# A change to a kernel

A Trainium2 kernel in raw Bass for eight cores. Each change is traced through the code before it is run; then its result is given, and at the end why.

## The inputs

The reference program's inputs, by name, type and shape, before any split over the cores:

~~~text
x: float32 [32, 128, 160]
ctx_2048: float32 [32, 128, 256]
L0_xattn_a1_wq: float32 [160, 1280]
L0_xattn_a1_wk: float32 [160, 1280]
L0_xattn_a1_wv: float32 [160, 1280]
L0_xattn_a1_wo: float32 [1280, 160]
L0_xattn_a1_bo: float32 [160]
L0_xattn_a2_wq: float32 [160, 1280]
L0_xattn_a2_wk: float32 [256, 1280]
L0_xattn_a2_wv: float32 [256, 1280]
L0_xattn_a2_wo: float32 [1280, 160]
L0_xattn_a2_bo: float32 [160]
L0_xattn_ff_w1: float32 [160, 1280]
L0_xattn_ff_b1: float32 [1280]
L0_xattn_ff_w2: float32 [640, 160]
L0_xattn_ff_b2: float32 [160]
L0_xattn_ln1_g: float32 [160]
L0_xattn_ln1_b: float32 [160]
L0_xattn_ln2_g: float32 [160]
L0_xattn_ln2_b: float32 [160]
L0_xattn_ln3_g: float32 [160]
L0_xattn_ln3_b: float32 [160]
L1_xattn_Wq: float32 [160, 160]
L1_xattn_Wk: float32 [160, 256]
L1_xattn_Wv: float32 [160, 256]
L1_xattn_Wk_ip: float32 [160, 256]
L1_xattn_Wv_ip: float32 [160, 256]
L1_xattn_Wo: float32 [160, 160]
L1_xattn_bo: float32 [160]
~~~

## The kernel

This version passes the check below. Parts that the changes do not touch are left out, as marked.

~~~python
from contextlib import ExitStack
import concourse.bass as bass
from concourse import mybir
F32 = mybir.dt.float32
F32R = mybir.dt.float32r
ACT = mybir.ActivationFunctionType
ALU = mybir.AluOpType
AX = mybir.AxisListType
CORES = 8
P = 128
B, N, C = 32 // CORES, 128, 160
T = B * N
CR = C - P
CTX = 256
KC = CTX // P
# ... lines 16 to 18 left out
FF = 4 * C
FT = FF // P
EPS = 1e-5
SCALE = float(DH) ** -0.5
VCH = 512
VCHUNKS = -(-INNER // VCH)
# ... lines 25 to 28 left out
QH = 32 // D1
Q1 = H1 // QH
W1 = B * Q1
SEGS = [(0, TEXT), (TEXT, N)]
GROUP_W = 2
OGROUPS = -(-Q1 // GROUP_W)
LAG_T, LAG_O = 3, 4
STEPS = PAIRS + LAG_O
UNITS = 2 * PAIRS
CTX_AT = 3
K_AHEAD = 2
V_LATE = {(0, 1): (0, 0), (0, 2): (0, 1), (0, 4): (1, 0), (0, 5): (1, 1), (0, 7): (2, 0), (0, 8): (2, 1), (1, 8): (2, 0), (1, 9): (2, 1)}
# ... lines 41 to 51 stand in the diff
def weight_chunks():
    order = [("k1", 0, 256), ("q1", 0, 256), ("v1", 0, 512), ("k1", 256, HALF), ("q1", 256, HALF), ("v1", 512, 1024),
             ("k1", HALF, INNER), ("q1", HALF, INNER), ("v1", 1024, INNER)]
    for name in ("k2", "v2", "q2", "w1"):
        order += [(name, 0, HALF), (name, HALF, INNER)]
# ... lines 57 to 62 left out
EARLY = 12
# ... lines 64 to 68 left out
CHUNKS_A_STEP = 2
# ... lines 70 to 72 left out
HT = T // 2
KEYS_AT = {(0, FT - 2): (2,), (0, FT - 1): (3,), (1, 0): (4,)}
# ... lines 75 to 92 left out
A_AT, B_AT = places(bank_tiles("q", "gate")), places(bank_tiles("k", "value"))
def v_slot(a, c):
    return (a + c) % 2
def build(nc, x_d, ctx_d, weights_d, rests_d, wo1, wo2, w2, b1_cols, rows, l1_kv, l1_wq, l1_wo, ident_d, mask_d, spread_d, out_d):
    es = ExitStack()
    with es:
        def sb(name, shape, dt=F32):
            return es.enter_context(nc.sbuf_tensor(name, shape, dt))
        def sem(name):
            return es.enter_context(nc.semaphore(name))
# ... lines 103 to 118 left out
        ident = sb("ident", [P, P])
        mask = sb("mask", [P, QH + 2 + Q1 * 32])
        spread = sb("spread", [P, OGROUPS, P])
# ... lines 122 to 124 left out
        head_mask, seg_mask, sum_cols = mask[:, 0:QH], mask[:, QH:QH + 2], mask[:, QH + 2:QH + 2 + Q1 * 32]
# ... lines 126 to 133 left out
        V = sb("V", [P, 2, B, VCH])
        prob = sb("prob", [P, 2, 2, T])
        pT = sb("pT", [P, 2, T])
        oT = sb("oT", [P, T])
# ... lines 138 to 140 left out
        nmx = sb("nmx", [P, 2, 2, B])
        den = sb("den", [P, 2, 2, B])
# ... lines 143 to 147 left out
        v_flat = V[:, :, :, :].rearrange("p a b n -> p (a b n)")
        hT = v_flat[:, 0:FT * T].rearrange("p (t n) -> p t n", t=FT)
        c_hi, c_lo = c_all[:, 0, :, :], c_all[:, 1, :, :]
        v_end = 2 * B * VCH
        gl = pT
        wo = [strA[:, :].rearrange("p (t n) -> p t n", n=C), strB[:, :].rearrange("p (t n) -> p t n", n=C)]
        kv_w0 = strA[:, FT * C:FT * C + 4 * C]
        kv_w = [t.rearrange("p (s n) -> p s n", s=2) for t in (kv_w0, kv_w1[:, :])]
        UNIT = Q1 * P
        kv_raw = [t[:, :, :].rearrange("p k n -> p (k n)")[:, UNIT:UNIT + 2 * C] for t in (qT, kT)]
        kv_raw += [v_flat[:, v_end - (i + 1) * 2 * C:v_end - i * 2 * C] for i in range(2)]
        assert max(B * VCH + UNIT, FT * T) <= v_end - 2 * 2 * C and UNIT + 2 * C <= 2 * T
        q_stack = [t.rearrange("p (g s d) -> p g s d", g=Q1, s=4) for t in
                   (strB[:, 2 * C:2 * C + UNIT], strB[:, 2 * C + UNIT:2 * C + 2 * UNIT], v_flat[:, B * VCH:B * VCH + UNIT],
                    staging[:, 2 * T:2 * T + UNIT])]
        k_stack = [t[:, :, :].rearrange("p k n -> p (k n)")[:, 0:UNIT].rearrange("p (g s d) -> p g s d", g=Q1, s=4)
                   for t in (qT, kT)]
        c_text, c_ip = (staging[:, i * KC * T:(i + 1) * KC * T].rearrange("p (k b n) -> p k b n", k=KC, b=B) for i in range(2))
        kT1 = staging[:, 2 * KC * T:2 * KC * T + W1 * N]
        wo3_at = 2 * KC * T + W1 * N
        wo3 = staging[:, wo3_at:wo3_at + OGROUPS * C].rearrange("p (k n) -> p k n", n=C)
        vx = [vz[:, i * H1 * 32:(i + 1) * H1 * 32] for i in range(2)]
        kbd = [split[name][i][:, k * T:(k + 1) * T] for name in ("k1", "v1") for i in range(2) for k in range(2)]
        qT1 = c_all[:, :, :, :].rearrange("p s k n -> p (s k) n")
        prob1 = prob[:, :, :, :].rearrange("p a h (q n) -> p (a h) q n", q=QH)
        wq_main = strB[:, 0:C]
        assert 2 * T + UNIT <= 2 * KC * T
# ... lines 175 to 196 stand in the diff
            sem(n) for n in ("ident_in", "ln1_in", "ln1_full", "rows_in", "const_in", "ctx_in", "wA_in", "wB_in", "kv1_in", "stored"))
        x_in = [sem(f"x_in{i}") for i in range(2)]
        stage_in = [sem(f"stage_in{i}") for i in range(SLOTS)]
        hi_done = [sem(f"hi_done{i}") for i in range(SLOTS)]
        lo_done = [sem(f"lo_done{i}") for i in range(SLOTS)]
        pool_const = sem("pool_const")
        stats_done, mv_ready, var_eps, rstd_ready, centred, scaled, ext_ready, nT_full, nhi_done, nlo_done, n_ready = (
            sem(n) for n in ("stats_done", "mv_ready", "var_eps", "rstd_ready", "centred", "scaled", "ext_ready", "nT_full",
                             "nhi_done", "nlo_done", "n_ready"))
        cT_full, chi_done, c_ready, cm_ready = (
            sem(n) for n in ("cT_full", "chi_done", "c_ready", "cm_ready"))
        a_full, b_full, a_done, b_done = (sem(n) for n in ("a_full", "b_full", "a_done", "b_done"))
        s_full, m_done, e_done, r_done, norm_done, t_full, t_done, o_full, o_done = (
            sem(n) for n in ("s_full", "m_done", "e_done", "r_done", "norm_done", "t_full", "t_done", "o_full", "o_done"))
        y_full, x_done, xb_ready = sem("y_full"), sem("x_done"), sem("xb_ready")
        xT_full, xT_done, khi_done, k_split, kT_full, kT1_done, kbd_done, v1_done = (
            sem(n) for n in ("xT_full", "xT_done", "khi_done", "k_split", "kT_full", "kT1_done", "kbd_done", "v1_done"))
        q_full, qhi_done, q_split, qT_full, qT1_done = (
            sem(n) for n in ("q_full", "qhi_done", "q_split", "qT_full", "qT1_done"))
# ... lines 216 to 221 stand in the diff
            name, part, c0, c1 = CHUNKS[i]
            k = i % SLOTS
            return staging[0:3 * CR if part == "rest" else P, k * HALF:k * HALF + c1 - c0]
        def hi_part(i):
            name, part, c0, c1 = CHUNKS[i]
# ... lines 227 to 237 left out
        def _(sp_eng):
# ... lines 239 to 258 left out
            sp_eng.dma_start(row[:, :, :], rows[2:10].unsqueeze(0).broadcast_to([P, 8, C])).then_inc(rows_in, 16)
            for i in range(LAYER_1, len(CHUNKS)):
                load(i)
                if i == CONST_AT:
                    sp_eng.dma_start(mask[:, :], mask_d).then_inc(const_in, 16)
                    sp_eng.dma_start(spread[:, :, :], spread_d).then_inc(const_in, 16)
# ... lines 265 to 269 left out
            sp_eng.dma_start(wo[0][:, 0:FT, :], w2.rearrange("(t p) n -> p t n", p=P)).then_inc(wA_in, 16)
# ... lines 271 to 273 left out
            sp_eng.dma_start(wo3, l1_wo.rearrange("k p n -> p k n")).then_inc(wo3_in, 16)
# ... lines 275 to 277 left out
            for b in range(B):
                sp_eng.wait_ge(x3_done, b + 1)
# ... lines 280 to 282 left out
        def _(pool):
# ... lines 284 to 297 left out
            def root(k):
                n, b0, b1 = PARTS[k]
                pool.wait_ge(mv_ready, B * n + b1)
                pool.tensor_tensor(rstd[:, 0, b0:b1], mv[:, b0:b1, 1], eps_t[:, b0:b1], ALU.add).then_inc(var_eps, 1)
                pool.wait_ge(var_eps, k + 1)
                pool.tensor_tensor(rstd[:, 1, b0:b1], rstd[:, 0, b0:b1], minus_half[:, b0:b1], ALU.pow).then_inc(rstd_ready, 1)
            def residual(f):
# ... lines 305 to 310 left out
                pool.tensor_tensor(xb[:, :, :], xc[:, :, :],
                                   row[:, 4 + f, :].unsqueeze(1).broadcast_to([P, B, C]), ALU.add).then_inc(xb_ready, 1)
            def normalise(u):
                for hh in range(2):
                    pool.wait_ge(r_done, 2 * u + hh + 1)
                    v = prob[:, u % 2, hh, :].rearrange("p (b n) -> p b n", b=B)
                    pool.tensor_tensor(v, v, rden[:, u % 2, hh, :].unsqueeze(2).broadcast_to([P, B, N]),
                                       ALU.mult).then_inc(norm_done, 1)
# ... lines 319 to 350 left out
            def key_halves(b):
                if b % 2 == 0:
                    pool.wait_ge(a_done, A_AT["kv", b] + 1)
                else:
                    pool.wait_ge(b_done, B_AT["kv", b] + 1)
                if b >= K_STACKS:
                    pool.wait_ge(kT_full, (Q1 * (b - K_STACKS + 1) - 1) // QGROUP + 1)
                k = kv_raw[b][:, 0:C].rearrange("p (g d) -> p g d", g=Q1).unsqueeze(2).broadcast_to([P, Q1, 2, 32])
                stack = k_stack[b % K_STACKS]
                pool.tensor_tensor(stack[:, :, 0:4:2, :].bitcast(F32R), k,
                                   zero.unsqueeze(2).unsqueeze(3).broadcast_to([P, Q1, 2, 32]), ALU.add).then_inc(khi_done, 1)
                pool.wait_ge(khi_done, b + 1)
                pool.tensor_tensor(stack[:, :, 1:4:2, :], k, stack[:, :, 0:4:2, :], ALU.subtract).then_inc(k_split, 1)
            def value_parts(b):
                pool.wait_ge(vx_zero, 1)
                if b >= 2:
                    pool.wait_ge(av1_full, Q1 * (b - 1))
                for first in range(GROUP_W):
                    count = len(range(first, Q1, GROUP_W))
                    v = kv_raw[b][:, C:2 * C].rearrange("p (g h d) -> p g h d", h=QH, d=D1)[:, first::GROUP_W]
                    for sg in range(2):
                        to = vx[b % 2].rearrange("p (g h r) -> p g h r", h=QH, r=32)[:, first::GROUP_W]
                        r0 = (2 * first + sg) * D1
                        last = pool.tensor_tensor(to[:, :, :, r0:r0 + D1], v,
                                                  seg_mask[:, sg:sg + 1].unsqueeze(2).unsqueeze(3).broadcast_to([P, count, QH, D1]),
                                                  ALU.mult)
                last.then_inc(v1_done, 1)
            def block_keys(w):
                pool.wait_ge(kT1_done, w // QGROUP + 1)
                if w >= KBD_SLOTS:
                    pool.wait_ge(s1_full, w - KBD_SLOTS + 1)
                pool.tensor_tensor(kbd[w % KBD_SLOTS].rearrange("p (h n) -> p h n", h=QH),
                                   kT1[:, w * N:(w + 1) * N].unsqueeze(1).broadcast_to([P, QH, N]),
                                   head_mask.unsqueeze(2).broadcast_to([P, QH, N]), ALU.mult).then_inc(kbd_done, 1)
# ... lines 385 to 390 left out
                key_halves(b)
            pool.wait_ge(const_in, 16 * 3)
            for w in range(KBD_SLOTS):
                block_keys(w)
                if w == 1:
# ... lines 396 to 405 stand in the diff
                act.wait_ge(stage_in[i % SLOTS], 16 * (i // SLOTS + 1))
                nc.scalar.activation(hi_part(i), slot(i), ACT.Copy).then_inc(hi_done[i % SLOTS], 1)
            def norm_halves(k):
                n, b0, b1 = PARTS[k]
                t = slice(b0 * N, b1 * N)
                act.wait_ge(nT_full, 2 * k + 1)
                nc.scalar.activation(n_hi[:, t], norm_banks[k][0][:, t], ACT.Copy).then_inc(nhi_done, 1)
                act.wait_ge(nT_full, 2 * k + 2)
                nc.scalar.activation(n_rest[0:3 * CR, t], norm_banks[k][1][0:3 * CR, t], ACT.Copy).then_inc(nhi_done, 1)
            def v_copy_a(a, c, j):
                n = min(VCH, INNER - c * VCH)
                act.wait_ge(a_full, A_AT["v", a, c, j] + 1)
                nc.scalar.activation(V[:, v_slot(a, c), 2 * j, 0:n], pA[:, 0:n], ACT.Copy).then_inc(a_done, 1)
            def q_copy(a, p):
                act.wait_ge(a_full, A_AT["q", a, p] + 1)
                if a * PAIRS + p >= 2:
                    act.wait_ge(s_full, 2 * (a * PAIRS + p - 1))
                nc.scalar.activation(qT[:, p % 2, :], pA[:, :], ACT.Copy, scale=SCALE).then_inc(a_done, 1)
            def t_copies(a, p):
                u = a * PAIRS + p
                for hh in range(2):
# ... lines 427 to 431 left out
                    nc.scalar.activation(pT[:, hh, :], pT_[:, :], ACT.Copy).then_inc(t_done, 1)
            def exps(a, p):
                u = a * PAIRS + p
                for hh in range(2):
# ... lines 436 to 438 left out
                    for b in range(B):
                        last = nc.scalar.activation(prob[:, u % 2, hh, b * N:(b + 1) * N], pS[hh][:, b * N:(b + 1) * N],
                                                    ACT.Exp, bias=nmx[:, u % 2, hh, b:b + 1],
                                                    accum_out=den[:, u % 2, hh, b:b + 1])
                    last.then_inc(e_done, 1)
            def kv_copy(b):
                if b % 2 == 0:
                    act.wait_ge(a_full, A_AT["kv", b] + 1)
                else:
                    act.wait_ge(b_full, B_AT["kv", b] + 1)
                bank = (pA, pB)[b % 2]
                nc.scalar.activation(kv_raw[b][:, 0:C], bank[:, 0:C], ACT.Copy, scale=SCALE1)
                nc.scalar.activation(kv_raw[b][:, C:2 * C], bank[:, C:2 * C],
                                     ACT.Copy).then_inc((a_done, b_done)[b % 2], 1)
            nc.scalar.dma_start(ident[:, :], ident_d).then_inc(ident_in, 16)
            nc.scalar.dma_start(ln1[:, :], rows[0:2].rearrange("r c -> (r c)").unsqueeze(0)).then_inc(ln1_in, 16)
# ... lines 455 to 463 left out
            for a in range(2):
                if a == 1:
                    for c, j in ((0, 0), (0, 1), (1, 0), (1, 1)):
# ... lines 467 to 469 left out
                        act.wait_ge(b_full, B_AT["v", 1, c, j] + 1)
                        nc.scalar.activation(V[:, v_slot(1, c), 2 * j + 1, :], pB[:, :], ACT.Copy).then_inc(b_done, 1)
                for s in range(STEPS):
# ... lines 473 to 477 left out
                    if a == 0 and s == CTX_AT:
                        for kc in range(KC):
                            act.wait_ge(cT_full, kc + 1)
                            nc.scalar.activation(c_hi[:, kc, :], pY[kc][:, :], ACT.Copy).then_inc(chi_done, 1)
# ... lines 482 to 487 left out
            def key_copy(j):
                act.wait_ge(kT_full, j + 1)
                nc.scalar.activation(kT1[:, j * T:(j + 1) * T], pS[j % 2][:, :], ACT.Copy).then_inc(kT1_done, 1)
            nc.scalar.activation(warm[:, 1:2], warm[:, 0:1], ACT.Gelu)
            def gate(h, t):
                k = h * FT + t
                act.wait_ge(a_full, A_AT["gate", h, t] + 1)
                if k == 0:
                    act.wait_ge(const_in, 16 * 3)
                if k >= 2:
                    act.wait_ge(b_done, B_AT["value", (k - 2) // FT, (k - 2) % FT] + 1)
                nc.scalar.activation(gl[:, k % 2, 0:HT], pA[:, 0:HT], ACT.Gelu, bias=b1c[:, FT + t:FT + t + 1]).then_inc(a_done, 1)
                for j in KEYS_AT.get((h, t), ()):
                    key_copy(j)
            def input_copies(i):
                act.wait_ge(xT_full, i + 1)
                t = slice(i * HT, (i + 1) * HT)
                nc.scalar.activation(xT[:, t], x_banks[i][:, 0:HT], ACT.Copy)
                nc.scalar.activation(xTr[:, t], x_banks[i][0:CR, HT:T], ACT.Copy).then_inc(xT_done, 1)
# ... lines 507 to 516 stand in the diff
                kv_copy(b)
            norm_halves(2)
            key_copy(0)
            for t in range(FT):
                gate(0, t)
# ... lines 522 to 524 left out
            for t in range(FT):
                gate(1, t)
                if t == 0:
                    input_copies(0)
                if t == 1:
                    for b in range(2):
                        query_high(b)
# ... lines 532 to 561 stand in the diff
                return nc.tensor.matmul(out, l, r, start=start, stop=stop, skip_group_check=True)
            waited = set()
            def weights_ready(name, cols):
                for i, (n, _, c0, c1) in enumerate(CHUNKS):
                    if n == name and c0 < cols.stop and cols.start < c1 and i not in waited:
                        waited.add(i)
                        pe.wait_ge(lo_done[i % SLOTS], i // SLOTS + 1)
            def terms(name, cols, toks, by_token):
                if name in ("k2", "v2"):
                    hi, lo = split[name]
                    pairs = [(w[:, kc, cols], c[:, kc, toks]) for kc in range(KC)
                             for w, c in ((hi, c_hi), (hi, c_lo), (lo, c_hi))]
                else:
                    hi, lo, rest = split[name]
                    pairs = [(hi[:, cols], n_hi[:, toks]), (lo[:, cols], n_hi[:, toks]), (hi[:, cols], n_lo[:, toks]),
                             (rest[:, cols], n_rest[0:3 * CR, toks])]
                return [(t, w) if by_token else (w, t) for w, t in pairs]
            def product(out, passes, norm):
                for i, (l, r) in enumerate(passes):
# ... lines 581 to 587 left out
                    last = mm(out, l, r, i == 0, i == len(passes) - 1)
                return last
            def into_a(i, name, cols, toks=slice(0, T), by_token=False, n=T, norm=None):
                weights_ready(name, cols)
                if i > 0:
                    pe.wait_ge(a_done, i)
                product(pA[:, 0:n], terms(name, cols, toks, by_token), norm).then_inc(a_full, 1)
            def into_b(i, name, cols, toks=slice(0, T), by_token=False, n=T, norm=None):
                weights_ready(name, cols)
                if i > 0:
                    pe.wait_ge(b_done, i)
                product(pB[:, 0:n], terms(name, cols, toks, by_token), norm).then_inc(b_full, 1)
# ... lines 600 to 627 left out
            def scores(a, p):
                u = a * PAIRS + p
                pe.wait_ge(a_done, A_AT["q", a, p] + 1)
                pe.wait_ge(b_done, B_AT["k", a, p] + 1)
# ... lines 632 to 640 left out
            def weigh(a, p):
# ... lines 642 to 645 left out
                pe.wait_ge(a_done, A_AT["v", a, p // 4, 1] + 1)
                pe.wait_ge(b_done, B_AT["v", a, p // 4, 1] + 1)
# ... lines 648 to 666 left out
            def keys_values(b, kc):
# ... lines 668 to 671 left out
                bank, done, full, at = (pA, a_done, a_full, A_AT) if b % 2 == 0 else (pB, b_done, b_full, B_AT)
                if kc == 0:
                    pe.wait_ge(done, at["kv", b])
# ... lines 675 to 678 left out
            def key_transposes(j):
# ... lines 680 to 683 left out
                pe.wait_ge(k_split, (QGROUP * j + QGROUP - 1) // Q1 + 1)
# ... lines 685 to 690 left out
            for i in range(WARM_UP):
                nc.tensor.transpose(pS0[:, 0:P], ident[:, :], ident[:, :])
                if i == ROW_AT:
                    pe.wait_ge(pool_const, 4)
                    pe.wait_ge(ln1_in, 16)
                    mm(pS1[:, 0:2 * C], ones[:, :], ln1[:, :], True, True).then_inc(ln1_full, 1)
# ... lines 697 to 741 left out
            def feed_forward(h, t):
                toks = slice(h * HT, (h + 1) * HT)
                if t < FT:
                    into_a(A_AT["gate", h, t], "w1", slice(FF + t * P, FF + (t + 1) * P), toks, n=HT,
                           norm=2 + h if t == 0 else None)
                    into_b(B_AT["value", h, t], "w1", slice(t * P, (t + 1) * P), toks, n=HT)
                for j in KEYS_AT.get((h, t), ()):
                    key_transposes(j)
                if t >= 1:
                    pe.wait_ge(b_done, B_AT["value", h, t - 1] + 1)
                    pe.wait_ge(n_ready, len(PARTS))
                    for b in range(2 * h, 2 * h + 2):
                        last = mm(yout(b), hT[:, t - 1, b * N:(b + 1) * N], wo[0][:, t - 1, :],
                                  t == 1 and b % 2 == 0, t == FT)
                    if t == FT:
# ... lines 757 to 764 stand in the diff
                    last = nc.tensor.transpose(x_banks[i][0:CR, (2 + k) * N:(3 + k) * N], xc[:, 2 * i + k, P:C], ident[:, :])
                last.then_inc(xT_full, 1)
            def queries(b):
                if b % 2 == 0:
                    pe.wait_ge(xT_done, b // 2 + 1)
                if b == 0:
                    pe.wait_ge(kT1_done, GROUPS)
                    pe.wait_ge(wB_in, 16 * 3)
                t = slice(b * N, (b + 1) * N)
                mm(q_at[b], xT[:, t], wq_main, b < 3, False)
# ... lines 775 to 783 stand in the diff
                    last = nc.tensor.transpose(qT_at[j][:, k * N:(k + 1) * N], q_stack[b][:, g, :, :].rearrange("p s d -> p (s d)"),
# ... lines 785 to 798 stand in the diff
            norm_transposes(2)
            key_transposes(0)
            for t in range(FT + 1):
                feed_forward(0, t)
# ... lines 803 to 805 left out
            for t in range(FT):
                feed_forward(1, t)
# ... lines 808 to 812 left out
                if t == 2:
                    query_transposes(0)
                if t == 3:
                    for w in range(2):
# ... lines 817 to 883 stand in the diff
                dve.wait_ge(hi_done[i % SLOTS], i // SLOTS + 1)
                lo, raw, hi = lo_operands(i)
                nc.vector.tensor_tensor(lo, raw, hi, ALU.subtract).then_inc(lo_done[i % SLOTS], 1)
            def high(i):
                dve.wait_ge(stage_in[i % SLOTS], 16 * (i // SLOTS + 1))
                if CHUNKS[i][0] == "w1" and CHUNKS[i - 1][0] != "w1":
                    dve.wait_ge(a_full, A_AT["q", 0, PAIRS - 1] + 1)
# ... lines 891 to 900 left out
            def norm_row(i):
                return pS1[:, i * C:(i + 1) * C] if i < 2 else row[:, i - 2, :]
            def norm_centre(k):
                n, b0, b1 = PARTS[k]
                for b in range(b0, b1):
                    dve.wait_ge(mv_ready, B * n + b + 1)
                    nc.vector.scalar_tensor_tensor(out=n_ext[:, b, 0:C], in0=xc[:, b, :], scalar=mv[:, b, 0:1],
                                                   in1=norm_row(2 * n), op0=ALU.subtract, op1=ALU.mult).then_inc(centred, 1)
            def norm_scale(k):
                n, b0, b1 = PARTS[k]
                dve.wait_ge(rstd_ready, k + 1)
                for b in range(b0, b1):
                    dve.wait_ge(centred, B * n + b + 1)
                    nc.vector.scalar_tensor_tensor(out=n_ext[:, b, 0:C], in0=n_ext[:, b, 0:C], scalar=rstd[:, 1, b:b + 1],
                                                   in1=norm_row(2 * n + 1), op0=ALU.mult, op1=ALU.add).then_inc(scaled, 1)
                    if b % 2 == 1:
                        dve.wait_ge(scaled, B * n + b + 1)
                        nc.vector.tensor_copy(n_ext[:, b - 1:b + 1, C:C + 2 * CR].rearrange("p b (s c) -> p b s c", s=2),
                                              n_ext[:, b - 1:b + 1, P:C].unsqueeze(2).broadcast_to([P, 2, 2, CR])).then_inc(
# ... lines 920 to 929 left out
            def v_copy_b(a, c, j):
                n = min(VCH, INNER - c * VCH)
                dve.wait_ge(b_full, B_AT["v", a, c, j] + 1)
                nc.vector.tensor_copy(V[:, v_slot(a, c), 2 * j + 1, 0:n], pB[:, 0:n]).then_inc(b_done, 1)
            def v_copies(a, c, j):
                n = min(VCH, INNER - c * VCH)
                dve.wait_ge(a_full, A_AT["v", a, c, j] + 1)
                nc.vector.tensor_copy(V[:, v_slot(a, c), 2 * j, 0:n], pA[:, 0:n]).then_inc(a_done, 1)
                v_copy_b(a, c, j)
            def k_copy(a, p):
                dve.wait_ge(b_full, B_AT["k", a, p] + 1)
                if a * PAIRS + p >= 2:
                    dve.wait_ge(s_full, 2 * (a * PAIRS + p - 1))
                nc.vector.tensor_copy(kT[:, p % 2, :], pB[:, :]).then_inc(b_done, 1)
# ... lines 944 to 949 left out
            def reciprocals(a, p):
                u = a * PAIRS + p
                for hh in range(2):
# ... lines 953 to 955 left out
                    nc.vector.reciprocal(rden[:, u % 2, hh, :], den[:, u % 2, hh, :]).then_inc(r_done, 1)
            def t_copy(a, p, hh):
# ... lines 958 to 961 left out
                nc.vector.tensor_copy(pT[:, hh, :], pT_[:, :]).then_inc(t_done, 1)
            def o_copy(a, p):
                dve.wait_ge(o_full, a * PAIRS + p + 1)
                nc.vector.tensor_copy(oT[:, :], pO[:, :]).then_inc(o_done, 1)
# ... lines 966 to 983 left out
            def split_chunks(s):
                first = EARLY + (s - 1) * CHUNKS_A_STEP
# ... lines 986 to 1029 left out
            def hidden(h, t):
                k = h * FT + t
                dve.wait_ge(b_full, B_AT["value", h, t] + 1)
                dve.wait_ge(a_done, A_AT["gate", h, t] + 1)
                nc.vector.scalar_tensor_tensor(out=hT[:, t, h * HT:(h + 1) * HT], in0=pB[:, 0:HT], scalar=b1c[:, t:t + 1],
                                               in1=gl[:, k % 2, 0:HT], op0=ALU.add, op1=ALU.mult).then_inc(b_done, 1)
            def query_lows(b):
                dve.wait_ge(qhi_done, 2 * (b // 2) + 2 if b >= 2 else b + 1)
# ... lines 1038 to 1074 stand in the diff
                nc.vector.tensor_tensor(xc[:, b, :], y1, xb[:, b, :], ALU.add).then_inc(x3_done, 1)
            dve.wait_ge(const_in, 16 * 3)
            for t in range(FT):
                hidden(0, t)
                if t == 0:
                    norm_lows(3)
            add_residual(2, [0])
            for t in range(FT):
                hidden(1, t)
# ... lines 1084 to 1107 stand in the diff
    from concourse.bass_utils import run_bass_kernel_spmd as run
    def f(name):
        return np.asarray(inputs[name])
    a = {"x": f("x"), "ctx": f("ctx_2048"), "wo1": f("L0_xattn_a1_wo"), "wo2": f("L0_xattn_a2_wo"), "w2": f("L0_xattn_ff_w2"),
         "b1_cols": f("L0_xattn_ff_b1").reshape(2 * FT, P).T}
# ... lines 1113 to 1121 left out
    kv = [np.concatenate([f(f"L1_xattn_Wk{s}").T, f(f"L1_xattn_Wv{s}").T], axis=1).reshape(KC, P, 2 * C) for s in ("", "_ip")]
    a["l1_kv"] = np.concatenate(kv, axis=2)
    a["l1_wq"] = f("L1_xattn_Wq").T
    heads_wo = f("L1_xattn_Wo").T.reshape(Q1, QH, D1, C)
    wo3 = np.zeros((OGROUPS, QH, GROUP_W, 2, D1, C), np.float32)
    for g in range(Q1):
        wo3[g // GROUP_W, :, g % GROUP_W] = heads_wo[g][:, None]
    a["l1_wo"] = wo3.reshape(OGROUPS, P, C)
    heads = np.arange(P)[:, None] % 32 // D1 == np.arange(QH)[None, :]
    text = np.arange(P)[:, None] < TEXT
    sums = np.zeros((P, Q1, 32), bool)
    sums[:, 0, 2 * Q1:] = True
    spread = np.zeros((QH, 32, OGROUPS, QH, GROUP_W, 2, D1), np.float32)
    for g in range(Q1):
        for sg in range(2):
            sums[:, g, 2 * g + sg] = (text if sg == 0 else ~text)[:, 0]
            for h in range(QH):
                spread[h, 2 * g + sg, g // GROUP_W, h, g % GROUP_W, sg] = 1.0
    a["mask"] = np.concatenate([heads, text, ~text, sums.reshape(P, Q1 * 32)], axis=1).astype(np.float32)
    a["spread"] = spread.reshape(P, OGROUPS, P)
    a["ident"] = np.eye(P, dtype=np.float32)
# ... lines 1143 to 1155 left out
~~~

## The check

Each version is built for the chip and then run in the instruction-level simulator with its race detector on. The run must end, and the outputs must be finite and agree with the reference within bounds. A version can fail by a data race, a semaphore race, a deadlock, NaN or inf, wrong values, a read of memory that it has not written, or a refusal by the build. The simulator fills memory that was never written with NaN and refuses most reads of bytes that still belong to an earlier tile.

## Change 1, to the kernel above

~~~diff
--- before.py
+++ after.py
@@ -41,11 +41,12 @@
 FILL_AT = STEPS - 2
 KV_AT = {PAIRS + 2: 0, PAIRS + 3: 1}
 WARM_UP, ROW_AT = 24, 2
-LAG1_T, LAG1_V = 2, 4
+ROUNDS = W1 // 2
+LAG1_T, LAG1_V = 2, 3
+SPLIT_ROUNDS = tuple(r for r in range(ROUNDS) if (2 * r + 1) % Q1 == 0)
 QGROUP = VCH // P
 GROUPS = W1 // QGROUP
 KBD_SLOTS = 8
-QUERY_AT = {4: 2, 6: 3}
 K_STACKS = 2
 HALF = INNER // 2
 SLOTS = 8
@@ -175,22 +176,28 @@
         xT = staging[:, 0:T]
         xTr = staging[0:CR, T:2 * T]
         oT1 = v_flat[:, 0:2 * OGROUPS * N].rearrange("p (b k n) -> p b k n", b=2, k=OGROUPS)
-        rden1 = v_flat[:, 2 * OGROUPS * N:2 * OGROUPS * N + N]
-        o_raw = v_flat[:, 2 * OGROUPS * N + N:2 * OGROUPS * N + N + OGROUPS * N]
-        pA, pB, pS0, pS1, pT_, pO, pY0, pY1 = (es.enter_context(nc.psum_tensor(n, [P, 512], F32)) for n in
-                                               ("pA", "pB", "pS0", "pS1", "pT_", "pO", "pY0", "pY1"))
+        o_at, r_at = 2 * OGROUPS * N, 2 * OGROUPS * N + (OGROUPS + 1) * N
+        o_raw, sums_raw = v_flat[:, o_at:o_at + OGROUPS * N], v_flat[:, o_at + OGROUPS * N:r_at]
+        rden1, r1_raw = v_flat[:, r_at:r_at + N], v_flat[:, r_at + N:r_at + N + OGROUPS * N]
+        odd_at = B * VCH + UNIT
+        pT_pairs = [[pT[:, 0, :], pT[:, 1, :]], [oT[:, :], v_flat[:, odd_at:odd_at + T]]]
+        assert r_at + N + OGROUPS * N <= B * VCH and odd_at + T <= v_end - 2 * 2 * C
+        pAB, pS01 = (es.enter_context(nc.psum_tensor(n, [P, 1024], F32)) for n in ("pAB", "pS01"))
+        pA, pB, pS0, pS1 = (pair[:, i * 512:(i + 1) * 512] for pair in (pAB, pS01) for i in range(2))
+        pT_, pO, pY0, pY1 = (es.enter_context(nc.psum_tensor(n, [P, 512], F32)) for n in ("pT_", "pO", "pY0", "pY1"))
+        pairs = [pS01, pAB]
         pS = [pS0, pS1]
         pY = [pY0, pY1]
         norm_banks = [(pT_, pO)] * 3 + [(pY0, pY1)]
-        x_banks = [pT_, pA]
+        x_banks = [pT_, pY1]
         q_at = [pS0[:, 0:C], pS1[:, 0:C], pY1[:, 0:C], pY1[:, C:2 * C]]
         pT1 = [pT_, pY0]
-        qT_at = [pY0 if j < 2 else pB for j in range(GROUPS)]
-        y1 = pA[:, 0:C]
-        o1 = [bank[:, 0:OGROUPS * N] for bank in (pO, pY1)]
-        sums1 = [bank[:, OGROUPS * N:OGROUPS * N + N] for bank in (pO, pY1)]
-        r1 = pA[:, 0:OGROUPS * N]
+        qT_at = [pY0 if j < 2 else pY1 for j in range(GROUPS)]
+        y1 = pY1[:, 0:C]
+        o1, sums1 = pO[:, 0:OGROUPS * N], pO[:, OGROUPS * N:OGROUPS * N + N]
+        r1 = pY1[:, 0:OGROUPS * N]
         r1_last = [bank[:, 0:N] for bank in (pB, pT_, pY0)]
+        tops = [t[:, :, :, :].rearrange("p a h b -> p (a h b)").rearrange("p (s h) -> p s h", s=2) for t in (nmx, den)]
         def yout(b):
             return pY[b // 2][:, (b % 2) * C:(b % 2) * C + C]
         ident_in, ln1_in, ln1_full, rows_in, const_in, ctx_in, wA_in, wB_in, kv1_in, stored = (
@@ -216,6 +223,7 @@
         s1_full, mx1_done, sub1_done, e1_done, t1_full, t1_done, av1_full, r1_done, r1_full, o_copied, o1_done, vx_zero = (
             sem(n) for n in ("s1_full", "mx1_done", "sub1_done", "e1_done", "t1_full", "t1_done", "av1_full", "r1_done",
                              "r1_full", "o_copied", "o1_done", "vx_zero"))
+        r1_copied, last_done = sem("r1_copied"), sem("last_done")
         y1_full, x3_done, wo3_in = sem("y1_full"), sem("x3_done"), sem("wo3_in")
         block = es.enter_context(nc.Block())
         def slot(i):
@@ -396,10 +404,19 @@
                     value_parts(0)
             value_parts(1)
             residual(3)
+            def attended(b):
+                pool.wait_ge(r1_copied, b + 1)
+                if b >= 2:
+                    pool.wait_ge(y1_full, b - 1)
+                pool.tensor_tensor(oT1[:, b % 2, :, :].rearrange("p k n -> p (k n)"), o_raw, r1_raw, ALU.mult).then_inc(o1_done, 1)
             for w in range(KBD_SLOTS, W1):
                 block_keys(w)
-                if w in (Q1 + LAG1_V + KBD_SLOTS - 1, W1 - 1):
-                    value_parts(2 if w < W1 - 1 else 3)
+                if w == W1 - 5:
+                    value_parts(2)
+            attended(0)
+            value_parts(3)
+            for b in range(1, B - 1):
+                attended(b)
         @block.scalar
         def _(act):
             def high(i):
@@ -507,10 +524,10 @@
             def query_copy(j):
                 act.wait_ge(qT_full, j + 1)
                 if j >= 4:
-                    act.wait_ge(s1_full, QGROUP * (j - 3))
+                    act.wait_ge(s1_full, QGROUP)
                 nc.scalar.activation(qT1[:, j % 4, :], qT_at[j][:, :], ACT.Copy).then_inc(qT1_done, 1)
             def query_high(b):
-                act.wait_ge(q_full, b + 1)
+                act.wait_ge(q_full, b + 1 if b < 2 else B)
                 q = q_at[b].rearrange("p (g d) -> p g d", g=Q1).unsqueeze(2).broadcast_to([P, Q1, 2, 32])
                 nc.scalar.activation(q_stack[b][:, :, 0:2, :].bitcast(F32R), q, ACT.Copy).then_inc(qhi_done, 1)
             for b in range(len(KV_AT), B):
@@ -532,30 +549,47 @@
                 if t == 2:
                     query_copy(0)
             nc.scalar.activation(warm[:, 1:2], warm[:, 0:1], ACT.Exp)
-            for s in range(W1 + LAG1_V + 2):
-                w = s - LAG1_T
-                if 0 <= w < W1:
+            def turned_copies(r):
+                for i in range(2):
+                    w = 2 * r + i
                     act.wait_ge(t1_full, w + 1)
-                    if w >= 2:
-                        act.wait_ge(av1_full, w - 1)
-                    nc.scalar.activation(pT[:, w % 2, :], pT1[w % 2][:, :], ACT.Copy).then_inc(t1_done, 1)
-                w = s
-                if w < W1:
-                    act.wait_ge(sub1_done, w + 1)
-                    nc.scalar.activation(prob1[:, w % 4, :, :], prob1[:, w % 4, :, :], ACT.Exp).then_inc(e1_done, 1)
-                if s == 1:
+                    if r >= 2:
+                        act.wait_ge(av1_full, w - 3)
+                    nc.scalar.activation(pT_pairs[r % 2][i], pT1[i][:, :], ACT.Copy).then_inc(t1_done, 1)
+            def window_exps(r):
+                act.wait_ge(sub1_done, r + 1)
+                both = prob1[:, 2 * (r % 2):2 * (r % 2) + 2, :, :]
+                nc.scalar.activation(both, both, ACT.Exp).then_inc(e1_done, 1)
+            def attended_copy(b):
+                act.wait_ge(av1_full, Q1 * (b + 1))
+                if b >= 1:
+                    act.wait_ge(o1_done, b)
+                if b < B - 1:
+                    nc.scalar.activation(v_flat[:, o_at:r_at], pO[:, :], ACT.Copy).then_inc(o_copied, 1)
+                else:
+                    act.wait_ge(r1_done, B)
+                    nc.scalar.activation(o_raw, o1, ACT.Copy).then_inc(o_copied, 1)
+            def spread_copy(b):
+                act.wait_ge(r1_full, b + 1)
+                nc.scalar.activation(r1_raw, r1, ACT.Copy).then_inc(r1_copied, 1)
+            query_copy(1)
+            for r in range(ROUNDS + LAG1_V):
+                if r == 1:
                     input_copies(1)
-                if s == 3:
+                if r in (5, 8, 10):
+                    attended_copy((5, 8, 10).index(r))
+                if 0 <= r - LAG1_T < ROUNDS:
+                    turned_copies(r - LAG1_T)
+                if r == 2:
                     for b in range(2, B):
                         query_high(b)
-                if s < W1 and s % QGROUP == 1 and s // QGROUP + 1 < GROUPS:
-                    query_copy(s // QGROUP + 1)
-                b, at = divmod(s - (Q1 - 1) - LAG1_V - 1, Q1)
-                if at == 0 and 0 <= b < B:
-                    act.wait_ge(r1_done, b + 1)
-                    if b >= 1:
-                        act.wait_ge(o1_done, b)
-                    nc.scalar.activation(o_raw, o1[b % 2], ACT.Copy).then_inc(o_copied, 1)
+                if r in (6, 9, 11):
+                    spread_copy((6, 9, 11).index(r))
+                if r < ROUNDS:
+                    window_exps(r)
+                if 3 <= r < 6:
+                    query_copy(r - 1)
+            attended_copy(B - 1)
         @block.tensor
         def _(pe):
             def mm(out, l, r, start, stop):
@@ -757,8 +791,6 @@
                         last.then_inc(y_full, 1)
             def input_transposes(i):
                 pe.wait_ge(x_done, 3 + i)
-                if i == 1:
-                    pe.wait_ge(a_done, len(A_AT))
                 for k in range(2):
                     nc.tensor.transpose(x_banks[i][:, k * N:(k + 1) * N], xc[:, 2 * i + k, 0:P], ident[:, :])
                 for k in range(2):
@@ -775,9 +807,7 @@
                 mm(q_at[b], xTr[:, t], rest1[:, :], False, b != 2).then_inc(q_full, 1)
             def query_transposes(j):
                 pe.wait_ge(q_split, (QGROUP * j + QGROUP - 1) // Q1 + 1)
-                if j == 2:
-                    pe.wait_ge(b_done, len(B_AT))
-                elif j > 0:
+                if j > 0:
                     pe.wait_ge(qT1_done, j)
                 for k in range(QGROUP):
                     b, g = divmod(QGROUP * j + k, Q1)
@@ -785,14 +815,67 @@
                                                ident[:, :])
                 last.then_inc(qT_full, 1)
             def window_scores(w):
+                r = w // 2
                 pe.wait_ge(kbd_done, w + 1)
                 pe.wait_ge(qT1_done, w // QGROUP + 1)
-                if w < 2:
+                if r == 0:
                     pe.wait_ge(q_split, w + 1)
+                elif r == 1:
+                    pe.wait_ge(a_done, len(A_AT))
+                    pe.wait_ge(b_done, len(B_AT))
                 else:
-                    pe.wait_ge(sub1_done, w - 1)
-                mm(pS[w % 2][:, :], qT1[:, w // QGROUP % 4, w % QGROUP * N:(w % QGROUP + 1) * N], kbd[w % KBD_SLOTS],
-                   True, True).then_inc(s1_full, 1)
+                    pe.wait_ge(sub1_done, r - 1)
+                mm(pairs[r % 2][:, w % 2 * 512:w % 2 * 512 + 512], qT1[:, w // QGROUP % 4, w % QGROUP * N:(w % QGROUP + 1) * N],
+                   kbd[w % KBD_SLOTS], True, True).then_inc(s1_full, 1)
+            def window_transposes(r):
+                pe.wait_ge(e1_done, r + 1)
+                for i in range(2):
+                    w = 2 * r + i
+                    if w == 1:
+                        pe.wait_ge(qT1_done, 2)
+                    if r >= 1:
+                        pe.wait_ge(t1_done, w - 1)
+                    for h in range(QH):
+                        last = nc.tensor.transpose(pT1[i][:, h * N:(h + 1) * N], prob1[:, w % 4, h, :], ident[:, :])
+                    last.then_inc(t1_full, 1)
+            def window_values(w):
+                b, g = divmod(w, Q1)
+                k, first = divmod(g, GROUP_W)
+                pe.wait_ge(t1_done, w + 1)
+                pe.wait_ge(v1_done, b + 1)
+                if g == 0 and b >= 1:
+                    pe.wait_ge(o_copied, b)
+                for h in range(QH):
+                    z = (g * QH + h) * 32
+                    mm(o1[32 * h:32 * h + 32, k * N:(k + 1) * N], vx[b % 2][:, z:z + 32],
+                       pT_pairs[w // 2 % 2][w % 2][:, h * N:(h + 1) * N], g == 0, first == GROUP_W - 1)
+                for h in range(QH):
+                    last = mm(sums1[32 * h:32 * h + 32, :], sum_cols[:, g * 32:g * 32 + 32],
+                              pT_pairs[w // 2 % 2][w % 2][:, h * N:(h + 1) * N], False, g == Q1 - 1)
+                last.then_inc(av1_full, 1)
+            def spread_sums(b):
+                pe.wait_ge(r1_done, b + 1)
+                if b >= 1:
+                    pe.wait_ge(x3_done, b)
+                else:
+                    pe.wait_ge(qT1_done, GROUPS)
+                for k in range(OGROUPS):
+                    if b == B - 1:
+                        mm(r1_last[k], spread[:, k, :], rden1, True, True).then_inc(r1_full, 1)
+                    else:
+                        last = mm(r1[:, k * N:(k + 1) * N], spread[:, k, :], rden1, True, True)
+                if b < B - 1:
+                    last.then_inc(r1_full, 1)
+            def y1_product(b):
+                if b == 0:
+                    pe.wait_ge(wo3_in, 16)
+                if b < B - 1:
+                    pe.wait_ge(o1_done, b + 1)
+                for k in range(OGROUPS):
+                    if b == B - 1:
+                        pe.wait_ge(last_done, k + 1)
+                    last = mm(y1, oT1[:, b % 2, k, :], wo3[:, k, :], k == 0, k == OGROUPS - 1)
+                last.then_inc(y1_full, 1)
             for b in range(len(KV_AT), B):
                 for kc in range(KC):
                     keys_values(b, kc)
@@ -817,67 +900,32 @@
                         window_scores(w)
                 if t == 4:
                     query_transposes(1)
-            for s in range(W1 + LAG1_V + 3):
-                if 2 <= s < W1:
-                    window_scores(s)
-                if 1 < s < W1 and s % QGROUP == 1 and s // QGROUP + 1 < GROUPS:
-                    query_transposes(s // QGROUP + 1)
-                if s == 0:
-                    feed_forward(1, FT)
-                if s == 2:
+            feed_forward(1, FT)
+            for r in range(1, ROUNDS + LAG1_V):
+                if r == 2:
                     input_transposes(1)
-                if s == 3:
+                if r < ROUNDS:
+                    for i in range(2):
+                        window_scores(2 * r + i)
+                if r - LAG1_V in SPLIT_ROUNDS:
+                    window_values(2 * (r - LAG1_V))
+                if 0 <= r - LAG1_T < ROUNDS:
+                    window_transposes(r - LAG1_T)
+                if r == 2:
                     for b in range(2, B):
                         queries(b)
-                w = s - LAG1_T
-                if 0 <= w < W1:
-                    pe.wait_ge(e1_done, w + 1)
-                    if w == 1:
-                        pe.wait_ge(qT1_done, 2)
-                    if w >= 2:
-                        pe.wait_ge(t1_done, w - 1)
-                    for h in range(QH):
-                        last = nc.tensor.transpose(pT1[w % 2][:, h * N:(h + 1) * N], prob1[:, w % 4, h, :], ident[:, :])
-                    last.then_inc(t1_full, 1)
-                w = s - LAG1_V
-                if 0 <= w < W1:
-                    b, g = divmod(w, Q1)
-                    k, first = divmod(g, GROUP_W)
-                    pe.wait_ge(t1_done, w + 1)
-                    pe.wait_ge(v1_done, b + 1)
-                    if g == 0:
-                        if b >= 2:
-                            pe.wait_ge(o1_done, b - 1)
-                        if b == 1:
-                            pe.wait_ge(q_split, B)
-                    for h in range(QH):
-                        z = (g * QH + h) * 32
-                        mm(o1[b % 2][32 * h:32 * h + 32, k * N:(k + 1) * N], vx[b % 2][:, z:z + 32],
-                           pT[:, w % 2, h * N:(h + 1) * N], g == 0, first == GROUP_W - 1)
-                    for h in range(QH):
-                        last = mm(sums1[b % 2][32 * h:32 * h + 32, :], sum_cols[:, g * 32:g * 32 + 32],
-                                  pT[:, w % 2, h * N:(h + 1) * N], False, g == Q1 - 1)
-                    last.then_inc(av1_full, 1)
-                b, at = divmod(s - (Q1 - 1) - LAG1_V - 1, Q1)
-                if at == 0 and 0 <= b < B:
-                    pe.wait_ge(r1_done, b + 1)
-                    if b >= 1:
-                        pe.wait_ge(x3_done, b)
-                    for k in range(OGROUPS):
-                        if b == B - 1:
-                            mm(r1_last[k], spread[:, k, :], rden1, True, True).then_inc(r1_full, 1)
-                        else:
-                            last = mm(r1[:, k * N:(k + 1) * N], spread[:, k, :], rden1, True, True)
-                    if b < B - 1:
-                        last.then_inc(r1_full, 1)
-                b, at = divmod(s - (Q1 - 1) - LAG1_V - 3, Q1)
-                if at == 0 and 0 <= b < B:
-                    if b == 0:
-                        pe.wait_ge(wo3_in, 16)
-                    for k in range(OGROUPS):
-                        pe.wait_ge(o1_done, b + 1 + (k if b == B - 1 else 0))
-                        last = mm(y1, oT1[:, b % 2, k, :], wo3[:, k, :], k == 0, k == OGROUPS - 1)
-                    last.then_inc(y1_full, 1)
+                if 3 <= r < 6:
+                    query_transposes(r - 1)
+                if r in (6, 9, 11):
+                    spread_sums((6, 9, 11).index(r))
+                if r in (7, 10):
+                    y1_product((7, 10).index(r))
+                if 0 <= r - LAG1_V < ROUNDS:
+                    for i in range(r - LAG1_V in SPLIT_ROUNDS, 2):
+                        window_values(2 * (r - LAG1_V) + i)
+            y1_product(B - 2)
+            spread_sums(B - 1)
+            y1_product(B - 1)
         @block.vector
         def _(dve):
             def low(i):
@@ -1038,37 +1086,34 @@
                 q = q_at[b].rearrange("p (g d) -> p g d", g=Q1).unsqueeze(2).broadcast_to([P, Q1, 2, 32])
                 stack = q_stack[b]
                 nc.vector.tensor_tensor(stack[:, :, 2:4, :], q, stack[:, :, 0:2, :], ALU.subtract).then_inc(q_split, 1)
-            def shift(w):
-                sc = pS[w % 2][:, :].rearrange("p (h n) -> p h n", h=QH)
-                top = nmx[:, w % 2, :, :]
-                dve.wait_ge(s1_full, w + 1)
+            def shift(r):
+                sc = pairs[r % 2][:, :].rearrange("p (h n) -> p h n", n=N)
+                to = prob1[:, 2 * (r % 2):2 * (r % 2) + 2, :, :].rearrange("p w h n -> p (w h) n")
+                top = tops[r % 2]
+                dve.wait_ge(s1_full, 2 * r + 2)
                 for sg, (s0, s1) in enumerate(SEGS):
                     nc.vector.tensor_reduce(top[:, sg, :], sc[:, :, s0:s1], AX.X, ALU.max, negate=True).then_inc(mx1_done, 1)
-                if w >= 4:
-                    dve.wait_ge(t1_full, w - 3)
+                if r >= 2:
+                    dve.wait_ge(t1_full, 2 * r - 2)
                 for sg, (s0, s1) in enumerate(SEGS):
-                    dve.wait_ge(mx1_done, 2 * w + sg + 1)
-                    last = nc.vector.tensor_tensor(prob1[:, w % 4, :, s0:s1], sc[:, :, s0:s1],
-                                                   top[:, sg, :].unsqueeze(2).broadcast_to([P, QH, s1 - s0]), ALU.add)
+                    dve.wait_ge(mx1_done, 2 * r + sg + 1)
+                    last = nc.vector.tensor_tensor(to[:, :, s0:s1], sc[:, :, s0:s1],
+                                                   top[:, sg, :].unsqueeze(2).broadcast_to([P, 2 * QH, s1 - s0]), ALU.add)
                 last.then_inc(sub1_done, 1)
             def sums_inverted(b):
-                dve.wait_ge(av1_full, Q1 * (b + 1))
+                if b < B - 1:
+                    dve.wait_ge(o_copied, b + 1)
+                else:
+                    dve.wait_ge(av1_full, W1)
                 if b >= 1:
                     dve.wait_ge(r1_full, b)
-                nc.vector.reciprocal(rden1, sums1[b % 2]).then_inc(r1_done, 1)
-            def attended(b):
-                dve.wait_ge(o_copied, b + 1)
-                if b >= 2:
-                    dve.wait_ge(y1_full, b - 1)
-                if b < B - 1:
-                    dve.wait_ge(r1_full, b + 1)
-                    nc.vector.tensor_tensor(oT1[:, b % 2, :, :].rearrange("p k n -> p (k n)"), o_raw, r1,
-                                            ALU.mult).then_inc(o1_done, 1)
-                else:
-                    for k in range(OGROUPS):
-                        dve.wait_ge(r1_full, b + 1 + k)
-                        nc.vector.tensor_tensor(oT1[:, b % 2, k, :], o_raw[:, k * N:(k + 1) * N], r1_last[k],
-                                                ALU.mult).then_inc(o1_done, 1)
+                nc.vector.reciprocal(rden1, sums_raw if b < B - 1 else sums1).then_inc(r1_done, 1)
+            def attended_last():
+                dve.wait_ge(o_copied, B)
+                for k in range(OGROUPS):
+                    dve.wait_ge(r1_full, B + k)
+                    nc.vector.tensor_tensor(oT1[:, (B - 1) % 2, k, :], o_raw[:, k * N:(k + 1) * N], r1_last[k],
+                                            ALU.mult).then_inc(last_done, 1)
             def result(b):
                 dve.wait_ge(xb_ready, 4)
                 dve.wait_ge(y1_full, b + 1)
@@ -1084,24 +1129,22 @@
                 if t == 1:
                     for b in range(2):
                         query_lows(b)
-                if t == 3:
-                    shift(0)
-            shift(1)
+            shift(0)
             add_residual(2, [1])
-            for s in range(W1 + LAG1_V + 4):
-                if 2 <= s < W1:
-                    shift(s)
-                if s in QUERY_AT:
-                    query_lows(QUERY_AT[s])
-                b, at = divmod(s - (Q1 - 1) - LAG1_V, Q1)
-                if at == 0 and 0 <= b < B:
-                    sums_inverted(b)
-                b, at = divmod(s - (Q1 - 1) - LAG1_V - 2, Q1)
-                if at == 0 and 0 <= b < B:
-                    attended(b)
-                b, at = divmod(s - (Q1 - 1) - LAG1_V - 4, Q1)
-                if at == 0 and 0 <= b < B:
-                    result(b)
+            for r in range(1, ROUNDS + LAG1_V):
+                if r < ROUNDS:
+                    shift(r)
+                if r == 2:
+                    for b in range(2, B):
+                        query_lows(b)
+                if r in (5, 8, 10):
+                    sums_inverted((5, 8, 10).index(r))
+                if r in (7, 10):
+                    result((7, 10).index(r))
+            result(B - 2)
+            sums_inverted(B - 1)
+            attended_last()
+            result(B - 1)
 def kernel(**inputs):
     import numpy as np
     import concourse.bacc as bacc
~~~

### Trace

1. The diff, hunk by hunk.
 - Constants: `ROUNDS`, `LAG1_V = 3`, `SPLIT_ROUNDS`; `QUERY_AT` goes.
 - Buffers: `sums_raw`, `r1_raw`, `pT_pairs`; PSUM pairs `pAB`, `pS01`. `x_banks[1]`, `qT_at[2:]`, `y1` and `r1` move to pY1; `o1` and `sums1` become pO alone; `tops` is new.
 - Semaphores: `r1_copied`, `last_done`.
 - Pool: `attended(b)`, and the `value_parts(2)` and `value_parts(3)` places.
 - ACT: the `query_copy` and `query_high` waits; rounds with `turned_copies`, `window_exps`, `attended_copy`, `spread_copy`.
 - PE: waits dropped from `input_transposes` and `query_transposes`; `window_scores` by pairs; new round helpers and loop.
 - DVE: `shift(r)` over two windows, `sums_inverted`, `attended_last`, new loop.

2. Constants. `kv_raw[b][:, 0:C]` split into Q1 groups of 32 gives Q1 = 5. Hence W1 = 20, ROUNDS = 10, QGROUP = 4, GROUPS = 5, and OGROUPS = 3. `SPLIT_ROUNDS` is (2, 7), whose windows are 4|5 and 14|15. The loops run r up to 12.

3. Space. v_end is 4096. `oT1` is 0..768, `o_raw` 768..1152, `sums_raw` 1152..1280, `rden1` 1280..1408, `r1_raw` 1408..1792, below 2048. `odd_at` is 2688 and its block ends at 3200, below 3456. hT ends at 2560 and `q_stack[2]` at 2688, so the odd pT block overlaps neither. PSUM takes 2+2+4 = 8 banks. Both conditions of the new assert hold.

4. Can `shift(r)` read one pair while PE writes it? It waits `s1_full >= 2*r + 2`, and PE reuses the pair after `sub1_done >= r - 1`. For r = 2 that is shift(0) finished. For r = 1, pAB needs `a_done` and `b_done` complete. Each matmul still writes one 512-column bank. Each tensor_tensor has one PSUM input. `top` is ordered by `mx1_done` 2r+1 and 2r+2. This closes.

5. prob1 and pT reuse. shift(2) writes windows 0 and 1 of `prob1` after `t1_full >= 2`. `turned_copies(2)` with w = 4 needs `av1_full >= 1`, and w = 5 needs 2: the earlier users of those buffers. `pT_pairs[0]` is also `gl`; before the first transposes PE passes `feed_forward(1, FT)`, which waits on the last `b_done`. Closes.

6. pO has one copy now. `window_values(5)` waits `o_copied >= 1`; ACT's `attended_copy(0)` at r = 5 waits `av1_full >= 5`, reached by `window_values(4)`, which PE issues early at r = 5. Its `t1_done >= 5` comes from ACT at r = 4. At b = 3, window 14 goes first at r = 10, then window 15 waits for `o_copied` 3. `attended_copy(2)` needs `o1_done` 2: `spread_sums(1)` at r = 9, `spread_copy(1)` at r = 9, then Pool's `attended(1)`. No cycle appears. Pool reads only SBUF in `attended`, which is legal for an engine without PSUM access.

7. pY1, in order of use. In the second feed-forward half it holds yout(2) and yout(3), then `x_banks[1]`. `input_transposes(1)` waits `x_done >= 4`, after `add_residual(2, [1])`. ACT copies it in `input_copies(1)`, raising `xT_done` to 2. `queries(2)` waits `xT_done >= 2` and then writes columns 0..160; `queries(3)` writes 160..320. `query_high(2)` waits `q_full >= B`, so ACT does not read the bank under query 3. `query_lows` waits `qhi_done >= 4`, so DVE and ACT are apart. Closes to this point.

8. The next writer of pY1 is `query_transposes(2)` at PE r = 3, through `qT_at = [pY0 if j < 2 else pY1 ...]`. Is it ordered after every read of the queries there? Its first wait is `pe.wait_ge(q_split, (QGROUP * j + QGROUP - 1) // Q1 + 1)`: (8 + 3) // 5 + 1 = 3. `q_split` rises once per `query_lows`, in the order 0, 1, 2, 3. Value 3 therefore says that `query_lows(2)` is finished. It says nothing of `query_lows(3)`, which reads `q_at[3]`, pY1 columns 160..320.
 The four transposes write columns 0..512 of pY1; k = 1 covers 128..256 and k = 2 covers 256..384, across those very columns.

9. Could another wait order it? The second wait is `qT1_done >= 2`, met by ACT's `query_copy(1)` before its round loop. Earlier at PE r = 3, `window_scores(6)` and `(7)` ask for `sub1_done >= 2`, which is shift(1), and `kbd_done` up to 8. `window_transposes(1)` asks for `e1_done >= 2` and `t1_done` up to 2, from ACT rounds 1 and 2 before `query_high(2)`.
 DVE runs shift(2) and then `query_lows(2)` and `query_lows(3)` in its r = 2. No PE wait up to this point reaches past `q_split` 3. `window_scores(8)` comes later, and its `sub1_done >= 3` reaches only shift(2). The removed `j == 2` wait on `b_done` belonged to bank pB and would not have covered this read either. The old `if b == 1: pe.wait_ge(q_split, B)`, which kept pY1's new writer behind the last query read, is gone.

10. Consequence. When `query_lows(2)` raises `q_split` to 3, PE may write pY1 while DVE reads query 3 from the same bank and columns. The Trainium skill's PSUM page says that two engines on one bank and quadrant collide, with wrong reads, and that the hardware does not arbitrate. The read and the write are unordered, so this is a write-after-read race.

11. Remaining places. `query_transposes(3)` asks for `q_split` 15 // 5 + 1 = 4, too late for j = 2. `query_copy(4)` reuses qT1 slot 0 after `s1_full >= 4`, which covers windows 0..3. `spread_sums(0)` waits `qT1_done >= 5` before r1 overwrites pY1. `y1_product(0)` follows `o1_done` 1, hence `r1_copied`. `spread_sums(1)` follows `x3_done` 1. The last spread uses pB, pT_ and pY0, idle after round 9; its `r1_full` values 4, 5, 6 match `B + k`. `last_done` is counted by DVE alone. All close.

12. Weighing. No deadlock, legality or space fault was found. The fault met is step 8: `query_transposes(2)` writes pY1 with only three of the four query reads proven done. DVE issues the fourth read directly after the increment that releases PE, so an overlap is likely, and the missing order is there on every schedule. The forecast is a data race on pY1 between PE's transposes and `query_lows(3)`.

Verdict before the run: it fails with a data race (chance of passing: 5 in 100).

### Result

The version failed with a data race.

~~~text
PsumBankConflict: PSUM bank conflict (core 0): PE WRITE(pY1) and the earlier DVE READ(pY1) both use PSUM bank 7, partitions 0-31, and nothing orders them: the earlier instruction is DVE instruction #269 and engine PE is only synchronized with DVE instructions through #268.
Prior Instruction I-3667 : DVE TensorTensor wait:S[qhi_done]>=4 out=[dt.float32@staging_set+1088:[[5120, 128], [128, 5], [1, 64]]] in=[dt.float32@pY1_set+160:[[512, 128], [32, 5], [0, 2], [1, 32]], dt.float32@staging_set+1024:[[5120, 128], [128, 5], [1, 64]]] op=AluOpType.subtract  update:S[q_split]++1
Current Instruction I-2657 :  PE Matmult wait:S[qT1_done]>=2 out=[dt.float32@pY1_set:[[512, 128], [1, 128]]] in=[dt.float32@ident_set:[[128, 128], [1, 128]], dt.float32@strB_set+1344:[[1600, 128], [1, 128]]] start_tensor_calc=True stop_tensor_calc=True is_transpose=True tile_size=(128, 128) tile_position=(0, 0) 
~~~

## Trying a fix

Steps 8 to 10 found it. `q_at[3]` starts at pY1 column 160, so DVE #269 is `query_lows(3)`; PE knows only #268, `query_lows(2)`. The PE Matmult waiting `qT1_done >= 2` is `query_transposes(2)`. It must wait for `q_split` B at the first pY1 transpose.

~~~diff
--- before.py
+++ after.py
@@ -807,5 +807,5 @@
                 mm(q_at[b], xTr[:, t], rest1[:, :], False, b != 2).then_inc(q_full, 1)
             def query_transposes(j):
-                pe.wait_ge(q_split, (QGROUP * j + QGROUP - 1) // Q1 + 1)
+                pe.wait_ge(q_split, (QGROUP * j + QGROUP - 1) // Q1 + 1 if j < 2 else B)
                 if j > 0:
                     pe.wait_ge(qT1_done, j)
~~~

`q_split` 4 puts all four DVE query reads, and through `qhi_done` 4 the ACT reads, before the first pY1 transpose. `query_lows(3)` needs only shift(2) and the queries, which PE issues at r = 2, so the longer wait adds no cycle. Transposes 3 and 4 already waited for 4. The remaining risk is a second fault, in the later pY1 and pO handovers or in left-out lines, that the first one hid; the recount of those handovers closes. Chance of passing: 84 in 100.

The patched version passed the check.

The run confirms that the longer wait orders all four query reads before the first transpose into pY1, in the simulator; the patched version was not run on a chip. It cures the fault. The text before the run names the needs of `query_lows(3)` too narrowly: it also waits for `qhi_done` 4, which ACT's `query_high(3)` gives in its r = 2. That needs only PE work issued before `query_transposes(2)`, so there is still no cycle. Only j = 2 changes, since j = 3 and 4 already waited for 4. Given up is the overlap of `query_transposes(2)` with `query_lows(3)`. A wait for B in the PE loop just before `query_transposes(2)` would also do.

## Why change 1 failed

The waits before a PSUM write have to cover every earlier access by another engine to the bank and the 32-partition quadrants that it writes, as well as the writer's own inputs. Here the query reads and the transposes cover all four quadrants. The count in `query_transposes` covers only the query stacks being read. Before the change, `qT_at[2]` was pB, guarded by `b_done`, and PE waited `q_split` for B before the first value matmul of b = 1, which wrote `o1[1]` in pY1.

A chip could be harmed too: the Trainium skill's PSUM page has a TensorE write and a VectorE read in one bank and quadrant at the same time raise an error and mostly corrupt the read (not run).

The trace in hindsight. Steps 8 and 9 decided it: the `q_split` count of 3, and the search that found no other PE wait reaching `query_lows(3)`. Step 10 named the bank rule that the check reports.

Step 11 is wrong in one detail: "pB, pT_ and pY0, idle after round 9" does not hold for pT_ and pY0. `window_transposes(9)` is issued in round 11 and writes them, and `turned_copies(9)` reads them there. `spread_sums(B - 1)` is still ordered, through `r1_done` 4, `av1_full` 20 and `t1_done` 20.

The patched version settles the remaining closures for the simulator only.

To carry over. When a tile moves to a PSUM bank that already holds other live tiles, recompute what orders its writer against the last accesses by other engines in that bank and the quadrants written; a count chosen for the writer's inputs need not cover them.
